# A change to a kernel

A Trainium2 kernel in raw Bass. Each change is traced through the code before it is run; then its result is given, and at the end why.

## The inputs

The reference program's inputs, by name, type and shape:

~~~text
L0_attn_x: float32 [1, 2048, 512]
L0_attn_w_qkv: float32 [512, 1536]
L0_attn_w_out: float32 [512, 512]
L0_attn_q_gain: float32 [16]
L0_ffn_gate_w: float32 [512, 8]
L0_ffn_w_gate: float32 [8, 512, 352]
L0_ffn_w_up: float32 [8, 512, 352]
L0_ffn_w_down: float32 [8, 352, 512]
L0_ffn_sw_gate: float32 [512, 704]
L0_ffn_sw_up: float32 [512, 704]
L0_ffn_sw_down: float32 [704, 512]
~~~

## The kernel

This version passes the check below. Parts that the changes do not touch are left out, as marked.

~~~python
from contextlib import ExitStack
import numpy as np
import concourse.bass as bass
import concourse.mybir as mybir
F32 = mybir.dt.float32
F32R = mybir.dt.float32r
BF16 = mybir.dt.bfloat16
I32 = mybir.dt.int32
U32 = mybir.dt.uint32
ALU = mybir.AluOpType
ACT = mybir.ActivationFunctionType
AX = mybir.AxisListType.X
P = 128
T, D = 2048, 512
NT, KC = T // P, D // P
HEADS, HD = 16, 32
HG = 4
NG = HEADS // HG
CH = 512
NC, TPC = T // CH, CH // P
E, TOPK, FH, FS = 8, 2, 352, 704
MAX_TILES = TOPK * T // P + E - 1
UNIT_EPS, LN_EPS = 1e-6, 1e-5
MASKED = -1.0e30
RSQRT_GUESS = float(0x5F3759DF)
# ... lines 26 to 56 stand in the diff
def step_of(slot):
    i = max(n for n in range(NC) if STEP_AT[n] <= slot)
    return i, slot - STEP_AT[i]
def build(nc, x, w_qkv, w_out, q_gain, gate_w, w_gate, w_up, w_down, sw_gate, sw_up, sw_down,
          rope_cos, rope_sin, numbers, out):
    with ExitStack() as ctx:
        def sem(name):
            return ctx.enter_context(nc.semaphore(name))
        BASE = -(-nc.sbuf_base // 32) * 32
        TOP = 229344
        def at(name, offset, shape, dt):
            size = int(np.prod(shape[1:])) * (2 if dt == BF16 else 4)
            assert BASE + offset + size <= TOP, (name, offset, size)
            return nc.alloc_sbuf_tensor_at(name, shape, dt, offset=BASE + offset)
        xT_h = at("xT_h", 0, [P, KC, T], F32R)
        xT_l = at("xT_l", 32768, [P, KC, T], F32R)
        k_stack = at("k_stack", 65536, [P, HG, T], F32R)
        q_stack = at("q_stack", 98304, [P, 2, HG, CH], F32R)
        v_sb = at("v_sb", 114688, [P, NT, P], F32)
        wqkv_h = at("wqkv_h", 122880, [P, KC, 3 * P], F32R)
        wqkv_l = at("wqkv_l", 129024, [P, KC, 3 * P], F32R)
        probs = at("probs", 135168, [P, 4, HG, CH], F32)
        x_in = at("x_in", 135168, [P, 4, D], F32)
        key_sum = at("key_sum", 167936, [P, HG, CH], F32)
        qk = at("qk", 176128, [P, 2, TPC, HG, HD], F32)
# ... lines 82 to 88 stand in the diff
        sin = at("sin", 204800, [P, NC, TPC, HD // 2], F32)
        ident = at("ident", 208896, [P, P], F32)
        ident_r = at("ident_r", 206848, [P, P], F32R)
        ident_b = at("ident_b", 209408, [P, P], BF16)
        mask_b = at("mask_b", 209664, [P, P], BF16)
        ones = at("ones", 209920, [P, HD], F32)
# ... lines 95 to 97 left out
        sq_sum = at("sq_sum", 210208, [P, 2, TPC, HG], F32)
        inv_norm = at("inv_norm", 210464, [P, 2, TPC, HG], F32)
        newton = at("newton", 210592, [P, 2, TPC, HG], F32)
        shift_now = at("shift_now", 212128, [P, 2], F32)
        inv_col = at("inv_col", 210720, [P, CH // 32], F32)
        scores = ctx.enter_context(nc.psum_tensor("scores", [P, 2, 2, CH], F32))
# ... lines 104 to 109 stand in the diff
        x_loaded = [sem(f"x_loaded{n}") for n in range(4)]
        x_turned, xT_high, xT_low = sem("x_turned"), sem("xT_high"), sem("xT_low")
        w_loaded, w_high, w_low = sem("w_loaded"), sem("w_high"), sem("w_low")
        qkv_done, qkv_copied = sem("qkv_done"), sem("qkv_copied")
# ... lines 114 to 121 stand in the diff
        y_copied, y_ready = sem("y_copied"), sem("y_ready")
        y_stored = [sem(f"y_stored{n}") for n in range(2)]
        x1T_h = at("x1T_h", 0, [P, KC, T], F32R)
        x1T_l = at("x1T_l", 32768, [P, KC, T], F32R)
        x1 = at("x1", 65536, [P, NT, D], F32)
        x_res = at("x_res", 193536, [P, 4, D], F32)
        rows = at("rows", 106496, [P, 4, D], F32)
        y_raw = at("y_raw", 114688, [P, 4, NG, P], F32)
        wo_l = at("wo_l", 122880, [P, NG, D], F32R)
        gw_raw = at("gw_raw", 131072, [P, KC, E], F32)
        gw_split = at("gw_split", 131200, [P, KC, 2 * E], F32R)
        wo_raw = at("wo_raw", 176128, [P, NG, D], F32)
# ... lines 134 to 138 left out
        GATE, UP, DOWN = 0, 2 * KC * FH, 4 * KC * FH
# ... lines 140 to 145 left out
        stage = at("stage", 201728, [P, 2, D], F32)
# ... lines 147 to 155 left out
        before = at("before", R0 + 4096, [P, 2, NT, E], F32)
# ... lines 157 to 163 left out
        tiles_of = at("tiles_of", 206240, [P, E], F32)
# ... lines 165 to 232 left out
        RAW_AT = [0, KC * FH, 2 * KC * FH]
# ... lines 234 to 253 left out
        def load_y(sp, t):
            sp.dma_start(y_of(t), y_dram[:, :, t * P:(t + 1) * P].rearrange("g p t -> p g t")).then_inc(y_loaded[t % 4], 16)
            sp.dma_start(x_of(t), x_rows[t * P:(t + 1) * P, :]).then_inc(y_loaded[t % 4], 16)
        def load_piece(sp, lot, piece):
# ... lines 258 to 261 left out
            src, to = weights_of(lot)[piece], raw[:, RAW_AT[piece]:]
            if piece < 2:
                sp.dma_start(to[:, 0:KC * FH].rearrange("p (k n) -> p k n", k=KC), src.rearrange("(k p) n -> p k n", p=P)).then_inc(ffn_loaded[piece], 16)
            else:
                sp.dma_start(to[:, 0:2 * D].rearrange("p (k n) -> p k n", k=2), src[0:2 * P].rearrange("(k p) n -> p k n", p=P)).then_inc(ffn_loaded[piece], 16)
                sp.dma_start(to[0:FH - 2 * P, 2 * D:3 * D], src[2 * P:FH]).then_inc(ffn_loaded[piece], 16)
        def tail_sync(sp):
            sp.wait_ge(pv_done, SLOTS * NG)
            for n in range(2):
                sp.wait_ge(y_stored[n], 16 * NC * NG // 2)
            for t in range(TPC, NT):
# ... lines 273 to 277 left out
                if t == 2 * TPC - 1:
                    sp.wait_ge(sums_done, len(ADDING) * NG)
# ... lines 280 to 283 left out
            def store_half(t):
                sp.wait_ge(down_read, t + 1)
                sp.dma_start(half_dram[t * P:(t + 1) * P, :], stage[:, t % 2]).then_inc(half_stored[t % 2], 16)
# ... lines 287 to 314 left out
        def tail_tensor(pe):
            pe.wait_ge(wo_high, 2)
            pe.wait_ge(wo_low, 2)
            for t in range(NT):
# ... lines 319 to 322 left out
                for m, (ys, ws) in enumerate(((y_h, wo_h), (y_l, wo_h), (y_h, wo_l))):
                    for g in range(NG):
                        mm = nc.tensor.matmul(z_ps[t % 2], ys[:, t % 2, g, :], ws[:, g, :],
                                              start=(m == 0 and g == 0), stop=(m == 2 and g == NG - 1))
                mm.then_inc(projected, 1)
# ... lines 328 to 356 left out
        def pe_tile(pe, j, half, odd):
# ... lines 358 to 367 left out
            if has_last(j):
# ... lines 369 to 371 left out
                for k, (k0, kn) in enumerate(HC):
                    mm = nc.tensor.transpose(ht_ps[0:kn, k * P:(k + 1) * P], hidden[:, k0:k0 + kn], ident[:])
# ... lines 374 to 380 left out
        def pe_tile_down(pe, j):
# ... lines 382 to 386 left out
            for m, (hs, low) in enumerate(((ht_h, 0), (ht_l, 0), (ht_h, 1))):
                for k, (k0, kn) in enumerate(HC):
                    mm = nc.tensor.matmul(out_tile[:], hs[0:kn, k, :], moving(slot_before, DOWN + (low * 3 + k) * D, D, kn),
                                          start=(m == 0 and k == 0), stop=(m == 2 and k == 2))
            mm.then_inc(tile_done, 1)
        def tile_product(to, slot, first):
            for m, (xs, low) in enumerate(((xt_h, 0), (xt_l, 0), (xt_h, 1))):
                for k in range(KC):
                    mm = nc.tensor.matmul(to[:, 0:FH], xs[:, k, :], moving(slot, first + (low * KC + k) * FH, FH),
                                          start=(m == 0 and k == 0), stop=(m == 2 and k == KC - 1))
            return mm
        def turn_x_tile(pe, i, half, odd):
# ... lines 399 to 406 left out
            for k in range(KC):
                mm = nc.tensor.transpose(xt_ps[:, k * P:(k + 1) * P], x_tile[:, odd, k * P:(k + 1) * P], ident[:])
            mm.then_inc(xs_turned, 1)
        def pe_turn_x1(pe, s):
# ... lines 411 to 413 left out
            for k in range(KC):
                mm = nc.tensor.transpose(x1T_ps[s % 2][:, k * P:(k + 1) * P], x1[:, s, k * P:(k + 1) * P], ident[:])
            mm.then_inc(x1_turned, 1)
        def pe_logits(pe, s):
# ... lines 418 to 420 left out
            for m, (xs, n) in enumerate(((x1T_h, 2 * E), (x1T_l, E))):
                for k in range(KC):
                    mm = nc.tensor.matmul(logits_ps[:, first:first + n], xs[:, k, s * P:(s + 1) * P], gw_split[:, k, 0:n],
                                          start=(m == 0 and k == 0), stop=(m == 1 and k == KC - 1))
            mm.then_inc(logits_done, 1)
        def moving(slot, first, n, rows_=P):
            return ffn_w[0:rows_, bass.ds(slot, 1), first:first + n].rearrange("p a n -> p (a n)")
        def pe_shared(pe, half):
# ... lines 429 to 434 left out
            for c in range(NC + 1):
                for hc, (h0, hn) in enumerate(HC):
                    b = half * NC + c
                    if c < NC:
# ... lines 439 to 441 left out
                        for which, at_ in enumerate((GATE, UP)):
                            for m, (xs, low) in enumerate(((x1T_h, 0), (x1T_l, 0), (x1T_h, 1))):
                                for k in range(KC):
                                    mm = nc.tensor.matmul(scores[0:hn, which, n % 2, :], stationary(slot, at_, low, k, h0, hn),
# ... lines 446 to 469 left out
                    if hc == 0 and c:
# ... lines 471 to 473 left out
                        for tt in range(TPC):
# ... lines 475 to 477 left out
                            for m, (hs, low) in enumerate(((hid_h, 0), (hid_l, 0), (hid_h, 1))):
                                for k, (k0, kn) in enumerate(HC):
                                    first = DOWN + (low * 3 + k) * D
                                    mm = nc.tensor.matmul(bank[n % 2][:], hs[0:kn, k, tt * P:(tt + 1) * P], ffn_w[0:kn, slot, first:first + D],
                                                          start=(m == 0 and k == 0), stop=(m == 2 and k == 2))
                            mm.then_inc(down_done, 1)
        def tail_scalar(act):
# ... lines 485 to 490 left out
            for t in range(NT + 2):
# ... lines 492 to 495 left out
                if t in LOT0_HIGH_AT:
                    piece = LOT0_HIGH_AT.index(t)
                    act.wait_ge(ffn_loaded[piece], 16 if piece < 2 else 32)
                    if piece == 0:
                        act.wait_ge(pv_done, SLOTS * NG)
# ... lines 501 to 510 left out
        def act_split_x(act, i, odd):
# ... lines 512 to 516 left out
            nc.scalar.copy(xt_h[:], xt_ps.rearrange("p (k n) -> p k n", k=KC)).then_inc(xt_high, 1)
            if not isinstance(i, int) or i + 2 < MAX_TILES:
                act.dma_start(x_tile[:, odd], xs_dram[bass.ds((i + 2) * P, P), :]).then_inc(xs_loaded[odd], 16)
        def act_tile(act, j, half, odd):
# ... lines 521 to 525 left out
            if has_last(j):
# ... lines 527 to 530 left out
                nc.scalar.copy(ht_h[0:FH - 2 * P, 2], ht_ps[0:FH - 2 * P, 2 * P:3 * P]).then_inc(ht_high, 1)
            if has_next(j):
                act_split_x(act, j + 1, 1 - odd)
            if has_last(j):
# ... lines 535 to 540 left out
                nc.scalar.copy(y_tile[:, 1 - odd], out_tile[:]).then_inc(tile_copied, 1)
                act.wait_ge(tile_copied, j)
                act.dma_start(ys_dram[bass.ds((j - 1) * P, P), :], y_tile[:, 1 - odd]).then_inc(ys_stored[1 - odd], 16)
        def act_norm(act, c, src, done, tiles=TPC):
            act.wait_ge(ln_ready, c + 1 if done is x1_ready else NC + c + 1)
# ... lines 546 to 551 left out
        def act_shared(act, half):
            for c in range(NC):
                b = half * NC + c
                for hc, (h0, hn) in enumerate(HC):
# ... lines 556 to 567 left out
                    nc.scalar.copy(hid_h[0:hn, hc], silu[0:hn, n % 2]).then_inc(hid_high, 1)
# ... lines 569 to 578 left out
        def layernorm(n, c):
# ... lines 580 to 582 left out
            nc.vector.tensor_scalar(var_eps[:], moments[:, :, 1], LN_EPS, None, ALU.add).then_inc(ln_steps, 1)
# ... lines 584 to 596 left out
        def tail_vector(dve):
            for t in range(NT + 2):
                if t < NT:
# ... lines 600 to 604 left out
                    nc.vector.tensor_tensor(rows[:, t % 4], z_ps[t % 2], x_of(t), ALU.add).then_inc(res_added, 1)
                    dve.wait_ge(res_added, t + 1)
                    nc.vector.bn_stats(stats[:, t % TPC], rows[:, t % 4]).then_inc(ln_steps, 1)
# ... lines 608 to 625 left out
            for i in range(TPC // 2, TPC):
                t = NT - TPC + i
                nc.vector.tensor_scalar(x1[:, t], x1[:, t], moments[:, i, 0:1], rstd[:, i:i + 1],
                                        ALU.subtract, ALU.mult).then_inc(last_ready, 1)
        def dve_split_x(dve, i):
            dve.wait_ge(xt_high, i + 1)
            nc.vector.tensor_tensor(xt_l[:], xt_ps.rearrange("p (k n) -> p k n", k=KC), xt_h[:].bitcast(F32),
                                    ALU.subtract).then_inc(xt_low, 1)
        def dve_tile(dve, j, half, odd):
            if has_last(j):
# ... lines 636 to 638 left out
                nc.vector.tensor_tensor(ht_l[0:FH - 2 * P, 2], ht_ps[0:FH - 2 * P, 2 * P:3 * P],
                                        ht_h[0:FH - 2 * P, 2].bitcast(F32), ALU.subtract).then_inc(ht_low, 1)
# ... lines 641 to 652 left out
        def dve_x1T(dve, s):
            dve.wait_ge(x1T_high, s + 1)
            nc.vector.tensor_tensor(x1T_l[:, :, s * P:(s + 1) * P],
                                    x1T_ps[s % 2].rearrange("p (k n) -> p k n", k=KC),
                                    x1T_h[:, :, s * P:(s + 1) * P].bitcast(F32), ALU.subtract).then_inc(x1T_low, 1)
        def dve_shared(dve, half):
            for c in range(NC):
                b = half * NC + c
                for hc, (h0, hn) in enumerate(HC):
# ... lines 662 to 667 left out
                    nc.vector.tensor_tensor(hid_l[0:hn, hc], silu[0:hn, n % 2], hid_h[0:hn, hc].bitcast(F32), ALU.subtract).then_inc(hid_low, 1)
# ... lines 669 to 679 left out
                for tt in range(TPC):
                    n = 4 * b + tt
                    dve.wait_ge(down_done, n + 1)
                    if half == 0:
                        if n >= 2:
                            dve.wait_ge(half_stored[n % 2], 16 * (n // 2))
                        nc.vector.tensor_copy(stage[:, n % 2], bank[n % 2][:]).then_inc(down_read, 1)
                    else:
                        t = n - NT
                        nc.vector.tensor_tensor(x1[:, t], bank[n % 2][:], x1[:, t], ALU.add).then_inc(down_read, 1)
                        dve.wait_ge(down_read, n + 1)
                        nc.vector.bn_stats(stats[:, tt], x1[:, t]).then_inc(ln_steps, 1)
        def add_extras(dve, t):
            dve.wait_ge(gathered[t % 4], 32 * (t // 4 + 1))
            dve.wait_ge(half_added, t + 1)
            for k in range(TOPK):
                nc.vector.scalar_tensor_tensor(x1[:, t], extra[:, t % 4, 1 + k], weight[:, k, t:t + 1], x1[:, t],
                                               ALU.mult, ALU.add).then_inc(extras_added, 1)
# ... lines 698 to 702 left out
        step = [0]
        def done(inst):
            inst.then_inc(router_steps, 1)
            step[0] += 1
            nc.vector.wait_ge(router_steps, step[0])
        def router(dve, part):
            ve = nc.vector
# ... lines 710 to 720 left out
            elif part == 1:
# ... lines 722 to 726 left out
                for k in range(TOPK):
                    done(ve.tensor_tensor(chosen[:, k], tile_numbers[:, 0:E].unsqueeze(1).broadcast_to(wide),
                                          top_float[:, :, k:k + 1].broadcast_to(wide), ALU.is_equal))
                done(ve.tensor_tensor(chosen_b[:], chosen[:, 0], chosen[:, 1], ALU.add))
                assert step[0] == CHOSEN_STEPS
            elif part == 2:
                dve.wait_ge(counted, 1)
                done(ve.tensor_copy(total[:], counts_ps[:, NT * E:2 * NT * E].rearrange("p (t e) -> p t e", e=E)))
                src = total[:]
                for n, far in enumerate((1, 2, 4, 8)):
                    to = before[:, n % 2]
                    done(ve.tensor_copy(to[:, 0:far], src[:, 0:far]))
# ... lines 739 to 745 stand in the diff
                src = tiles_of[:]
                for n, far in enumerate((1, 2, 4)):
                    to = tile_end[:, n % 2]
                    done(ve.tensor_copy(to[:, 0:far], src[:, 0:far]))
                    done(ve.tensor_tensor(to[:, far:E], src[:, far:E], src[:, 0:E - far], ALU.add))
                    src = to
                done(ve.tensor_tensor(tile_start[:], src, tiles_of[:], ALU.subtract))
                done(ve.scalar_tensor_tensor(place[:], tile_start[:].unsqueeze(1).broadcast_to(wide), float(P), before[:, 0], ALU.mult, ALU.add))
                done(ve.tensor_tensor(place[:], place[:], counts_ps[:, 0:NT * E].rearrange("p (t e) -> p t e", e=E), ALU.add))
                for k in range(TOPK):
                    done(ve.tensor_tensor(product[:], chosen[:, k], place[:], ALU.mult))
# ... lines 757 to 778 left out
        def split_piece(pool, lot, piece):
# ... lines 780 to 782 left out
            for src, (high, low) in areas:
                one = ones[0:src.shape[0], 0:1].broadcast_to(list(src.shape))
                last = nc.gpsimd.tensor_tensor(high, src, one, ALU.mult)
            last.then_inc(ffn_high, 1)
            pool.wait_ge(ffn_high, m + 1)
            for src, (high, low) in areas:
                last = nc.gpsimd.tensor_tensor(low, src, high.bitcast(F32), ALU.subtract)
# ... lines 790 to 795 stand in the diff
            nc.gpsimd.tensor_tensor(wo_l[:], wo_raw[:], wo_h[:].bitcast(F32), ALU.subtract).then_inc(wo_low, 1)
            nc.gpsimd.tensor_tensor(gw_split[:, :, E:2 * E], gw_raw[:], gw_split[:, :, 0:E].bitcast(F32), ALU.subtract).then_inc(wo_low, 1)
        def tail_gpsimd(pool):
            for t in range(NT):
                pool.wait_ge(y_high, t + 1)
                if t >= 2:
                    pool.wait_ge(projected, t - 1)
                nc.gpsimd.tensor_tensor(y_l[:, t % 2], y_of(t), y_h[:, t % 2].bitcast(F32), ALU.subtract).then_inc(y_low, 1)
# ... lines 804 to 828 left out
            for t in range(NT):
# ... lines 830 to 835 left out
                nc.gpsimd.tensor_tensor(x1[:, t], x1[:, t], extra[:, t % 4, 0], ALU.add).then_inc(half_added, 1)
        x_rows = x.rearrange("b s d -> (b s) d")
        block = ctx.enter_context(nc.Block())
        def later(g):
            return not isinstance(g, int) or g > 0
# ... lines 841 to 857 left out
        def _(sp):
            for t in range(NT):
# ... lines 860 to 862 left out
                if t == 3:
                    load_w(sp, 0)
                    sp.dma_start(tile_numbers[:], numbers.rearrange("(a h) -> a h", a=1).broadcast_to([P, MAX_TILES])).then_inc(numbers_loaded, 16)
                    for to, of in ((cos, rope_cos), (sin, rope_sin)):
                        for c in range(NC):
                            sp.dma_start(to[:, c], of[c * CH:(c + 1) * CH, :].rearrange("(t p) f -> p t f", p=P)).then_inc(tables_loaded, 16)
# ... lines 869 to 890 stand in the diff
        def pe_project(g, c, tt):
            n = 4 * (NC * g + c) + tt
            if tt == 0 and c == 0:
                nc.tensor.wait_ge(w_high, g + 1)
            if later(g) or c or tt:
                nc.tensor.wait_ge(qkv_copied, n)
            tok = slice((TPC * c + tt) * P, (TPC * c + tt + 1) * P)
            for m, (xs, ws) in enumerate(((xT_h, wqkv_h), (xT_l, wqkv_h), (xT_h, wqkv_l))):
                if tt == 0 and c == 0 and m == 2:
                    nc.tensor.wait_ge(w_low, g + 1)
                for k in range(KC):
# ... lines 902 to 927 stand in the diff
                    nc.tensor.wait_ge(exp_done, 2 * n + p - 1)
                for hh in range(2):
                    h = 2 * p + hh
                    diagonal = j >= TPC * i
                    mm = nc.tensor.matmul(scores[:, p, hh, lo:CH], k_stack[0:3 * HD, h, j * P:(j + 1) * P],
                                          q_stack[0:3 * HD, i % 2, h, lo:CH], start=True, stop=not diagonal)
                    if diagonal:
                        mm = nc.tensor.matmul(scores[:, p, hh, lo:lo + P], ident_b[:], mask_b[:],
                                              start=False, stop=True)
                mm.then_inc(scores_ready, 1)
        def pe_values(g, slot):
            i, j = step_of(slot)
            n, step = SLOTS * g + slot, NC * g + i
# ... lines 941 to 943 left out
            if j == 0 and (later(g) or i):
                nc.tensor.wait_ge(y_copied, step)
            lo = max(0, (j - TPC * i) * P)
            last = TPC * (i + 1) - 1
            if slot in DIRECT:
                first = min(DIRECT & set(range(STEP_AT[i], STEP_AT[i + 1]))) == slot
                if first and (later(g) or i):
                    nc.tensor.wait_ge(sums_read, step)
# ... lines 952 to 954 left out
            for h in range(HG):
                mm = nc.tensor.matmul(y_ps[HD * h:HD * (h + 1), lo:CH],
                                      v_sb[:, j, HD * h:HD * (h + 1)], probs[:, slot % 4, h, lo:CH],
                                      start=(j == 0), stop=(j == last))
            mm.then_inc(pv_done, 1)
        def pe_sums(g, i):
            nc.tensor.wait_ge(sum_dve, added(g, STEP_AT[i + 1] - 1))
            nc.tensor.wait_ge(sum_pool, added(g, STEP_AT[i + 1] - 1))
            for h in range(HG):
                mm = nc.tensor.matmul(sums_ps[HD * h:HD * (h + 1), :], ones[:], key_sum[:, h, :], start=False, stop=False)
            mm.then_inc(sums_done, 1)
        @block.tensor
        def _(pe):
            pe.wait_ge(consts_ready, 1)
            for t in range(NT):
# ... lines 970 to 972 left out
                for k in range(KC):
                    mm = nc.tensor.transpose(scores[:, (t % 4) // 2, t % 2, k * P:(k + 1) * P],
                                             x_in[:, t % 4, k * P:(k + 1) * P], ident[:])
                mm.then_inc(x_turned, 1)
                if 0 <= t - FIRST_AFTER < TPC:
                    pe.wait_ge(xT_low, TPC)
                    pe.wait_ge(xT_high, TPC)
                    pe.wait_ge(ident_ready, 1)
# ... lines 981 to 1004 stand in the diff
        def act_copy_qkv(g, c, tt):
            C = NC * g + c
# ... lines 1007 to 1014 stand in the diff
            rows = qkv_ps[:, 0:2 * P].rearrange("p (w h d) -> p w h d", w=2, h=HG)
            nc.scalar.copy(qk[:, :, tt], rows)
            if tt == 0 and (later(g) or c):
                nc.scalar.wait_ge(q_roped, 2 * C)
                nc.scalar.wait_ge(k_roped, 2 * C)
            nc.scalar.activation(squares[:, :, tt], rows, ACT.Square)
# ... lines 1021 to 1033 stand in the diff
            if later(g) or i >= 2:
                nc.scalar.wait_ge(y_stored[i % 2], 16 * (NC // 2 * g + i // 2))
            nc.scalar.copy(y_norm[:, i % 2, :], y_ps[:]).then_inc(y_copied, 1)
        def act_exp(g, slot):
            i, j = step_of(slot)
            n = SLOTS * g + slot
            lo = max(0, (j - TPC * i) * P)
            if not later(g) and slot == 3:
                nc.scalar.wait_ge(zero_filled, 16)
            if not later(g) and slot == 0:
                nc.scalar.wait_ge(x_turned, NT)
            if later(g) or slot >= 4:
                nc.scalar.wait_ge(pv_done, n - 3)
                before = added(g if slot >= 4 else g - 1, (slot - 4) % SLOTS)
                if later(g) or before:
                    nc.scalar.wait_ge(sum_dve, before)
                    nc.scalar.wait_ge(sum_pool, before)
            for p in range(2):
                nc.scalar.wait_ge(scores_ready, 2 * n + p + 1)
                nc.scalar.activation(probs[:, slot % 4, 2 * p:2 * p + 2, lo:CH], scores[:, p, :, lo:CH], ACT.Exp,
                                     bias=shift_now[:, p:p + 1]).then_inc(exp_done, 1)
        @block.scalar
        def _(act):
            for t in range(NT):
                act.wait_ge(x_turned, t + 1)
                nc.scalar.copy(xT_h[:, :, t * P:(t + 1) * P],
# ... lines 1060 to 1068 stand in the diff
                else:
                    act.wait_ge(exp_done, 2 * SLOTS * g)
                nc.scalar.copy(shift_now[:], shift[:, bass.ds(2 * g, 2)]).then_inc(shift_copied, 1)
                act.wait_ge(shift_copied, g + 1)
                for slot in range(SLOTS):
                    act_exp(g, slot)
                    if slot in STEP_AT and (slot or later(g)):
                        i = STEP_AT.index(slot)
                        act_copy_y(g if i else g - 1, (i - 1) % NC)
# ... lines 1078 to 1084 stand in the diff
        def dve_split_w(g):
            nc.vector.wait_ge(w_loaded, 48 * (g + 1))
            if later(g):
                nc.vector.wait_ge(qkv_done, 16 * g)
            nc.vector.tensor_copy(wqkv_h[:], wqkv_raw[:]).then_inc(w_high, 1)
        def dve_rsqrt(out, work, arg, ready, steps):
            n = steps
            for do in range(2):
                if do == 0:
                    nc.vector.tensor_scalar(out.bitcast(I32), arg.bitcast(I32), 1, None, ALU.arith_shift_right).then_inc(ready, 1)
                else:
                    nc.vector.tensor_scalar(out.bitcast(I32), out.bitcast(I32), -1.0, RSQRT_GUESS, ALU.mult, ALU.add).then_inc(ready, 1)
                n += 1
                nc.vector.wait_ge(ready, n)
            for _ in range(3):
                nc.vector.scalar_tensor_tensor(work, out, -0.5, out, ALU.mult, ALU.mult).then_inc(ready, 1)
                nc.vector.wait_ge(ready, n + 1)
                nc.vector.tensor_tensor(work, work, arg, ALU.mult).then_inc(ready, 1)
                nc.vector.wait_ge(ready, n + 2)
                nc.vector.scalar_tensor_tensor(out, work, 1.5, out, ALU.add, ALU.mult).then_inc(ready, 1)
                nc.vector.wait_ge(ready, n + 3)
                n += 3
        def dve_norms(g, c):
            C = NC * g + c
            nc.vector.wait_ge(qkv_copied, 4 * (C + 1))
            nc.vector.tensor_reduce(sq_sum[:], squares[:], AX, ALU.add).then_inc(norm_steps, 1)
            nc.vector.wait_ge(norm_steps, 13 * C + 1)
            nc.vector.tensor_scalar(sq_sum[:], sq_sum[:], UNIT_EPS, None, ALU.add).then_inc(norm_steps, 1)
            nc.vector.wait_ge(norm_steps, 13 * C + 2)
            if later(g) or c:
                nc.vector.wait_ge(normed, C)
            dve_rsqrt(inv_norm[:], newton[:], sq_sum[:], norm_steps, 13 * C + 2)
            nc.vector.tensor_tensor(inv_norm[:, 0], inv_norm[:, 0],
                                    gain[:, bass.ds(HG * g, HG)].unsqueeze(1).broadcast_to([P, TPC, HG]),
                                    ALU.mult).then_inc(inv_normed, 1)
            nc.vector.wait_ge(inv_normed, C + 1)
            rows = qk[:].rearrange("p w t h d -> p (w t h) d")
            nc.vector.tensor_tensor(rows, rows, inv_norm[:].rearrange("p w t h -> p (w t h)").unsqueeze(2)
                                    .broadcast_to([P, 2 * TPC * HG, HD]), ALU.mult).then_inc(normed, 1)
            rotate(nc.vector, 0, C, c, q_products, q_roped)
        def rotate(engine, which, C, c, products, done):
            half, shape = HD // 2, [P, TPC, HG // 2, HD // 2]
            even, prod = qk[:, which, :, 0::2, :], rope_prod[:, which]
            first, second = even[:, :, :, 0:half], even[:, :, :, half:HD]
            cs, sn = [table[:, c].unsqueeze(2).broadcast_to(shape) for table in (cos, sin)]
            engine.wait_ge(normed, C + 1)
            engine.tensor_tensor(prod[:, 0], first, cs, ALU.mult)
            engine.tensor_tensor(prod[:, 1], second, sn, ALU.mult)
            engine.tensor_tensor(prod[:, 2], first, sn, ALU.mult)
            engine.tensor_tensor(prod[:, 3], second, cs, ALU.mult).then_inc(products, 1)
# ... lines 1135 to 1161 stand in the diff
            lo = max(0, (j - TPC * i) * P)
            nc.vector.wait_ge(exp_done, 2 * n + 2)
            if later(g) or added(g, slot) > 1:
                nc.vector.wait_ge(sum_dve, added(g, slot) - 1)
            if slot == first_added(i):
                if later(g) or i > ADDING[0]:
                    nc.vector.wait_ge(sums_done, sums_before(g, i))
                nc.vector.tensor_copy(key_sum[:, 0:3, :], probs[:, slot % 4, 0:3, :]).then_inc(sum_dve, 1)
            else:
                nc.vector.tensor_tensor(key_sum[:, 0:3, lo:CH], key_sum[:, 0:3, lo:CH], probs[:, slot % 4, 0:3, lo:CH],
                                        ALU.add).then_inc(sum_dve, 1)
        def dve_outputs(g, i):
            step = NC * g + i
            nc.vector.wait_ge(pv_done, SLOTS * g + STEP_AT[i + 1])
            if later(g) or i:
                nc.vector.wait_ge(y_ready, step)
            nc.vector.transpose(inv_sum[:], sums_ps[:]).then_inc(sums_read, 1)
            nc.vector.wait_ge(sums_read, step + 1)
            nc.vector.reciprocal(inv_col[:], inv_sum[:].rearrange("p (b n) -> p b n", n=32)[:, :, 0]).then_inc(sums_inverted, 1)
            nc.vector.wait_ge(sums_inverted, 2 * step + 1)
            nc.vector.transpose(inv_sum[:], inv_col[:].unsqueeze(2).broadcast_to([P, CH // 32, 32])).then_inc(sums_inverted, 1)
            nc.vector.wait_ge(sums_inverted, 2 * step + 2)
            nc.vector.wait_ge(y_copied, step + 1)
            nc.vector.tensor_tensor(y_norm[:, i % 2, :], y_norm[:, i % 2, :], inv_sum[:], ALU.mult).then_inc(y_ready, 1)
        @block.vector
        def _(dve):
            dve.wait_ge(consts_ready, 1)
            nc.vector.tensor_copy(ident_r[:], ident[:]).then_inc(ident_ready, 1)
            for t in range(NT):
                dve.wait_ge(xT_high, t + 1)
                nc.vector.tensor_tensor(xT_l[:, :, t * P:(t + 1) * P],
                                        scores[:, (t % 4) // 2, t % 2, :].rearrange("p (k n) -> p k n", k=KC),
                                        xT_h[:, :, t * P:(t + 1) * P].bitcast(F32), ALU.subtract).then_inc(xT_low, 1)
                if t == 3:
                    dve_split_w(0)
                if t == NORM_AFTER:
# ... lines 1198 to 1201 left out
                    dve.wait_ge(shift_steps, 2)
                    pairs = gain_abs[:].rearrange("p (a b) -> p a b", b=2)
                    nc.vector.tensor_tensor(shift[:], pairs[:, :, 0], pairs[:, :, 1], ALU.max).then_inc(shift_steps, 1)
                    dve.wait_ge(shift_steps, 3)
                    nc.vector.tensor_scalar(shift[:], shift[:], EXP_SAFE, 0.0, ALU.subtract, ALU.max).then_inc(shift_steps, 1)
# ... lines 1207 to 1222 stand in the diff
                    if slot not in DIRECT:
                        dve_add_keys(g, slot)
# ... lines 1225 to 1232 stand in the diff
            dve_outputs(NG - 1, NC - 1)
            tail_vector(dve)
        def pool_split_w(g):
            nc.gpsimd.wait_ge(w_high, g + 1)
            nc.gpsimd.tensor_tensor(wqkv_l[:], wqkv_raw[:], wqkv_h[:].bitcast(F32), ALU.subtract).then_inc(w_low, 1)
        def pool_rotate(g, c):
            rotate(nc.gpsimd, 1, NC * g + c, c, k_products, k_roped)
        def pool_add_keys(g, slot):
            i, j = step_of(slot)
            n = SLOTS * g + slot
# ... lines 1243 to 1249 left out
            if slot == first_added(i):
                nc.gpsimd.tensor_tensor(key_sum[:, 3, :], new, ones[:, 0:1].broadcast_to([P, CH]), ALU.mult).then_inc(sum_pool, 1)
            else:
                nc.gpsimd.tensor_tensor(key_sum[:, 3, lo:CH], key_sum[:, 3, lo:CH], new, ALU.add).then_inc(sum_pool, 1)
# ... lines 1254 to 1305 left out
~~~

## The check

Each version is built for the chip and then run in the instruction-level simulator with its race detector on. The run must end, and the outputs must be finite and agree with the reference within bounds. A version can fail by a data race, a semaphore race, a deadlock, NaN or inf, wrong values, a read of memory that it has not written, or a refusal by the build. The simulator fills memory that was never written with NaN and refuses most reads of bytes that still belong to an earlier tile.

## Change 1, to the kernel above

~~~diff
--- before.py
+++ after.py
@@ -26,31 +26,32 @@
 EXP_SAFE = 80.0
 STEP_AT = [0, 4, 12, 24, 40]
 SLOTS = STEP_AT[-1]
-PROJECT_AT = {(2, 0): 0, (2, 1): 1, (2, 2): 3, (2, 3): 4,
+PROJECT_AT = {(2, 0): 1, (2, 1): 2, (2, 2): 3, (2, 3): 4,
               (3, 0): 7, (3, 1): 9, (3, 2): 10, (3, 3): 11,
               (0, 0): 25, (0, 1): 26, (0, 2): 27, (0, 3): 28,
               (1, 0): 32, (1, 1): 32, (1, 2): 34, (1, 3): 35}
-NORMALISE_AT = {(2, 0): 4, (2, 1): 5, (2, 2): 7,
-                (3, 0): 11, (3, 1): 13, (3, 2): 15,
-                (0, 0): 29, (0, 1): 30, (0, 2): 30,
-                (1, 0): 36, (1, 1): 37, (1, 2): 39}
-TURN_AT = {(2, 0): 8, (2, 1): 9, (2, 2): 10, (2, 3): 11,
-           (3, 0): 17, (3, 1): 18, (3, 2): 19, (3, 3): 20,
-           (0, 0): 32, (0, 1): 33, (0, 2): 34, (0, 3): 35,
-           (1, 0): 0, (1, 1): 1, (1, 2): 2, (1, 3): 3}
+NORMALISE_AT = {(2, 0): 5, (2, 1): 6,
+                (3, 0): 11, (3, 1): 13,
+                (0, 0): 29, (0, 1): 30,
+                (1, 0): 36, (1, 1): 37}
+TURN_AT = {(2, 0): 8, (2, 1): 9,
+           (3, 0): 15, (3, 1): 16,
+           (0, 0): 31, (0, 1): 32,
+           (1, 0): 38, (1, 1): 39}
+LOAD_W_AT = 18
 SPLIT_W_AT = 22
 SPLIT_WO_AT = 26
 DIRECT = set(range(STEP_AT[1])) | {4, 5, 6, 10, 11, 14, 15, 23, 28, 29, 30, 36, 38, 39}
 ADDING = [i for i in range(NC) if any(n not in DIRECT for n in range(STEP_AT[i], STEP_AT[i + 1]))]
-NORM_AFTER, SPLIT_AFTER = 7, 11
+NORM_AFTER = 7
 FIRST_AFTER = 5
-LATE_AT = {(False, 2, 1): 0}
 def first_added(i):
     return min(n for n in range(STEP_AT[i], STEP_AT[i + 1]) if n not in DIRECT)
 def work_at(table, slot, g):
+    if table is TURN_AT and isinstance(g, int) and g == 0 and slot == 0:
+        for which in range(2):
+            yield 0, 1, which
     for (c, part), at in table.items():
-        if isinstance(g, int) and g == 0 and c in (1, 2) and at < 4 and table is not NORMALISE_AT:
-            at = LATE_AT.get((table is TURN_AT, c, part), at)
         ahead = c < 2 and slot >= STEP_AT[3]
         if at == slot and (not isinstance(g, int) or g + ahead < NG):
             yield g + ahead, c, part
@@ -82,7 +83,8 @@
         squares = at("squares", 180224, [P, 2, TPC, HG, HD], F32)
         rope_prod = at("rope_prod", 180224, [P, 2, 4, TPC, HG // 2, HD // 2], F32)
         wqkv_raw = at("wqkv_raw", 176128, [P, KC, 3 * P], F32)
-        split = at("split", 184320, [P, 2, TPC, HG, 3, HD], F32R)
+        turned_h = at("turned_h", 184320, [P, 2, CH], F32R)
+        turned_l = at("turned_l", 188416, [P, 2, CH], F32R)
         y_norm = at("y_norm", 196608, [P, 2, CH], F32)
         inv_sum = at("inv_sum", 200704, [P, CH], F32)
         cos = at("cos", 202752, [P, NC, TPC, HD // 2], F32)
@@ -104,6 +106,7 @@
         bank = [ctx.enter_context(nc.psum_tensor(f"bank{n}", [P, CH], F32)) for n in range(4)]
         y_ps, sums_ps, qkv_ps, turn_ps = bank
         y_dram = nc.dram_tensor("y_scratch", [NG, P, T], F32, kind="Internal").ap()
+        turn_dram = nc.dram_tensor("turn_scratch", [NC, 2, 2, P, CH], F32, kind="Internal").ap()
         consts_ready, ident_ready, mask_filled = sem("consts_ready"), sem("ident_ready"), sem("mask_filled")
         tables_loaded = sem("tables_loaded")
         shift_steps, shift_copied = sem("shift_steps"), sem("shift_copied")
@@ -114,8 +117,9 @@
         norm_steps, inv_normed, sums_inverted = sem("norm_steps"), sem("inv_normed"), sem("sums_inverted")
         normed = sem("normed")
         q_products, k_products, q_roped, k_roped = sem("q_products"), sem("k_products"), sem("q_roped"), sem("k_roped")
-        split_high, split_low = sem("split_high"), sem("split_low")
-        turned, q_ready, k_ready = sem("turned"), sem("q_ready"), sem("k_ready")
+        turned, turn_high, turn_low = sem("turned"), sem("turn_high"), sem("turn_low")
+        turn_stored = [sem(f"turn_stored{n}") for n in range(2)]
+        q_stacked, k_stacked = sem("q_stacked"), sem("k_stacked")
         scores_ready, exp_done, pv_done = sem("scores_ready"), sem("exp_done"), sem("pv_done")
         sum_dve, sum_pool = sem("sum_dve"), sem("sum_pool")
         sums_done, sums_read = sem("sums_done"), sem("sums_read")
@@ -739,7 +743,7 @@
                     done(ve.tensor_tensor(to[:, far:NT], src[:, far:NT], src[:, 0:NT - far], ALU.add))
                     src = to
                 done(ve.tensor_tensor(before[:, 0], before[:, 1], total[:], ALU.subtract))
-                done(ve.tensor_scalar(tiles_of[:], before[:, 1, NT - 1], P - 1.0, None, ALU.add))
+                done(ve.tensor_scalar(tiles_of[:], before[:, 1, NT - 1], 1.0, P - 1.0, ALU.max, ALU.add))
                 done(ve.tensor_copy(tiles_int[:], tiles_of[:]))
                 done(ve.tensor_scalar(tiles_int[:], tiles_int[:], 7, None, ALU.arith_shift_right))
                 done(ve.tensor_copy(tiles_of[:], tiles_int[:]))
@@ -790,6 +794,8 @@
             last.then_inc(ffn_low, 1)
         def pool_split_wo(pool):
             pool.wait_ge(wo_loaded, 32)
+            for which in range(2):
+                pool.wait_ge(turn_stored[which], 32 * NC * NG)
             nc.gpsimd.tensor_tensor(wo_h[:], wo_raw[:], ones[:, 0:1].unsqueeze(2).broadcast_to([P, NG, D]), ALU.mult).then_inc(wo_high, 1)
             nc.gpsimd.tensor_tensor(gw_split[:, :, 0:E], gw_raw[:], ones[:, 0:1].unsqueeze(2).broadcast_to([P, KC, E]), ALU.mult).then_inc(wo_high, 1)
             pool.wait_ge(wo_high, 2)
@@ -869,22 +875,49 @@
                     sp.dma_start(gain[:], q_gain.rearrange("(a h) -> a h", a=1).broadcast_to([P, HEADS])).then_inc(tables_loaded, 16)
             sp.wait_ge(zero_made, 1)
             sp.dma_start(xs_dram.rearrange("(j p) d -> p j d", p=P), zeros[:].unsqueeze(1).broadcast_to([P, MAX_TILES, D])).then_inc(zero_filled, 16)
+            def stack(g, c, which):
+                C = NC * g + c
+                n = 2 * C + which
+                stacked, to = ((q_stacked, q_stack[:, c % 2]), (k_stacked, k_stack[:, :, c * CH:(c + 1) * CH]))[which]
+                parts = ((0, 0, 1), (0, 1, 0))[which]
+                sp.wait_ge(turn_high, n + 1)
+                sp.dma_start(turn_dram[c, which, 0], turned_h[:, which].bitcast(F32)).then_inc(turn_stored[which], 16)
+                sp.wait_ge(turn_low, n + 1)
+                sp.dma_start(turn_dram[c, which, 1], turned_l[:, which].bitcast(F32)).then_inc(turn_stored[which], 16)
+                if C:
+                    sp.wait_ge(stacked, 48 * C)
+                if which and g:
+                    sp.wait_ge(scores_ready, 2 * (SLOTS * (g - 1) + STEP_AT[3] + TPC * (c + 1)))
+                if not which and (g or c >= 2):
+                    there = g if c >= 2 else g - 1
+                    sp.wait_ge(scores_ready, 2 * (SLOTS * there + STEP_AT[(c - 2) % 4 + 1]))
+                sp.wait_ge(turn_stored[which], 32 * (C + 1))
+                for s, part in enumerate(parts):
+                    sp.dma_start(to[s * HD:(s + 1) * HD].bitcast(F32),
+                                 turn_dram[c, which, part].rearrange("(h d) n -> d h n", d=HD)).then_inc(stacked, 16)
+            def store_y(g, i):
+                step = NC * g + i
+                sp.wait_ge(y_ready, step + 1)
+                sp.dma_start(y_dram[g, :, i * CH:(i + 1) * CH], y_norm[:, i % 2, :]).then_inc(y_stored[i % 2], 16)
             def group(g):
-                for i in range(NC):
-                    if i == 2:
-                        sp.wait_ge(split_high, 4 * g + 4)
-                        sp.wait_ge(split_low, 2 * (4 * g + 4))
+                for slot in range(SLOTS):
+                    for gg, c, which in work_at(TURN_AT, slot, g):
+                        stack(gg, c, which)
+                    if slot in STEP_AT and slot:
+                        store_y(g, STEP_AT.index(slot) - 1)
+                    if slot == LOAD_W_AT:
+                        sp.wait_ge(turned, 2 * (4 * g + 4))
                         if has_following(g):
                             load_w(sp, g + 1)
                         else:
                             sp.dma_start(wo_raw[:], w_out.rearrange("(g p) n -> p g n", p=P)).then_inc(wo_loaded, 16)
                             sp.dma_start(gw_raw[:], gate_w.rearrange("(k p) n -> p k n", p=P)).then_inc(wo_loaded, 16)
-                            sp.wait_ge(y_stored[0], 16 * (NC * g + i) // 2)
+                            sp.wait_ge(y_stored[0], 16 * (NC * g + 2) // 2)
                             for t in range(TPC):
                                 load_y(sp, t)
-                    step = NC * g + i
-                    sp.wait_ge(y_ready, step + 1)
-                    sp.dma_start(y_dram[g, :, i * CH:(i + 1) * CH], y_norm[:, i % 2, :]).then_inc(y_stored[i % 2], 16)
+                store_y(g, NC - 1)
+            for which in range(2):
+                stack(0, 0, which)
             for g in range(NG):
                 group(g)
             tail_sync(sp)
@@ -902,26 +935,25 @@
                     mm = nc.tensor.matmul(qkv_ps[:, 0:3 * P], xs[:, k, tok], ws[:, k, :],
                                           start=(m == 0 and k == 0), stop=(m == 2 and k == KC - 1))
             mm.then_inc(qkv_done, 1)
-        def pe_turn(g, c, h, which):
+        def pe_turn(g, c, which):
             C = NC * g + c
-            if h == 0 and which:
-                nc.tensor.wait_ge(split_high, C + 1)
-                nc.tensor.wait_ge(split_low, 2 * (C + 1))
-            if not which:
-                nc.tensor.wait_ge(k_ready, 4 * C + h + 1)
-            elif later(g) or c or h:
-                nc.tensor.wait_ge(q_ready, 4 * C + h)
+            if which == 0:
+                nc.tensor.wait_ge(q_roped, 2 * (C + 1))
+            else:
+                nc.tensor.wait_ge(k_roped, 2 * (C + 1))
+            if later(g) or c or which:
+                nc.tensor.wait_ge(turn_low, 2 * C + which)
             for tt in range(TPC):
-                mm = nc.tensor.matmul(turn_ps[0:3 * HD, tt * P:(tt + 1) * P],
-                                      split[:, which, tt, h, :, :].rearrange("p s d -> p (s d)"), ident_r[:],
-                                      start=True, stop=True)
+                mm = nc.tensor.transpose(turn_ps[:, tt * P:(tt + 1) * P],
+                                         qk[:, which, tt].rearrange("p h d -> p (h d)"), ident[:])
             mm.then_inc(turned, 1)
         def pe_scores(g, slot):
             i, j = step_of(slot)
             n = SLOTS * g + slot
             if j == 0:
-                nc.tensor.wait_ge(q_ready, 4 * (NC * g + i + 1))
-                nc.tensor.wait_ge(k_ready, 4 * (NC * g + i + 1))
+                nc.tensor.wait_ge(q_stacked, 48 * (NC * g + i + 1))
+            if j == TPC * i:
+                nc.tensor.wait_ge(k_stacked, 48 * (NC * g + i + 1))
             lo = max(0, (j - TPC * i) * P)
             for p in range(2):
                 if later(g) or slot:
@@ -981,24 +1013,19 @@
                     pe_project(0, 0, t - FIRST_AFTER)
             pe.wait_ge(xT_low, NT)
             pe.wait_ge(xT_high, NT)
-            for h in range(HG):
-                pe_turn(0, 0, h, 1)
-                pe_turn(0, 0, h, 0)
-                pe_project(0, 1, h)
+            for which in range(2):
+                pe_turn(0, 0, which)
+            for tt in range(TPC):
+                pe_project(0, 1, tt)
             def group(g):
                 for slot in range(SLOTS):
                     pe_scores(g, slot)
                     for work in work_at(PROJECT_AT, slot, g):
                         pe_project(*work)
-                    turns = list(work_at(TURN_AT, slot, g))
-                    for n, work in enumerate(turns):
-                        pe_turn(*work, 1)
-                        if n + 1 < len(turns):
-                            pe_turn(*work, 0)
+                    for work in work_at(TURN_AT, slot, g):
+                        pe_turn(*work)
                     if slot or later(g):
                         pe_values(g if slot else g - 1, (slot - 1) % SLOTS)
-                    for work in turns[-1:]:
-                        pe_turn(*work, 0)
             each_group(pe, group)
             pe_values(NG - 1, SLOTS - 1)
             tail_tensor(pe)
@@ -1007,8 +1034,7 @@
             n = 4 * C + tt
             nc.scalar.wait_ge(qkv_done, n + 1)
             if tt == 0 and (later(g) or c):
-                nc.scalar.wait_ge(split_high, C)
-                nc.scalar.wait_ge(split_low, 2 * C)
+                nc.scalar.wait_ge(turned, 2 * C)
             if tt == 0 and c == 0:
                 nc.scalar.wait_ge(w_high, g + 1)
                 nc.scalar.wait_ge(w_low, g + 1)
@@ -1021,13 +1047,12 @@
             if later(g):
                 nc.scalar.wait_ge(pv_done, SLOTS * (g - 1) + STEP_AT[3] + 4 * c + tt + 1)
             nc.scalar.copy(v_sb[:, TPC * c + tt, :], qkv_ps[:, 2 * P:3 * P]).then_inc(qkv_copied, 1)
-        def act_copy_q(g, c, h):
+        def act_turn_high(g, c, which):
             C = NC * g + c
-            nc.scalar.wait_ge(turned, 8 * C + 2 * h + 2)
-            if h == 0 and (later(g) or c >= 2):
-                there = g if c >= 2 else g - 1
-                nc.scalar.wait_ge(scores_ready, 2 * (SLOTS * there + STEP_AT[(c - 2) % 4 + 1]))
-            nc.scalar.copy(q_stack[0:3 * HD, c % 2, h, :], turn_ps[0:3 * HD, :]).then_inc(q_ready, 1)
+            nc.scalar.wait_ge(turned, 2 * C + which + 1)
+            if later(g) or c:
+                nc.scalar.wait_ge(turn_stored[which], 32 * C)
+            nc.scalar.copy(turned_h[:, which], turn_ps[:]).then_inc(turn_high, 1)
         def act_copy_y(g, i):
             step = NC * g + i
             nc.scalar.wait_ge(pv_done, SLOTS * g + STEP_AT[i + 1])
@@ -1060,9 +1085,10 @@
                                scores[:, (t % 4) // 2, t % 2, :].rearrange("p (k n) -> p k n", k=KC)).then_inc(xT_high, 1)
                 if 0 <= t - FIRST_AFTER < TPC:
                     act_copy_qkv(0, 0, t - FIRST_AFTER)
-            for h in range(HG):
-                act_copy_q(0, 0, h)
-                act_copy_qkv(0, 1, h)
+            for which in range(2):
+                act_turn_high(0, 0, which)
+            for tt in range(TPC):
+                act_copy_qkv(0, 1, tt)
             def group(g):
                 if not later(g):
                     nc.scalar.wait_ge(shift_steps, 5)
@@ -1078,7 +1104,7 @@
                     for work in work_at(PROJECT_AT, slot, g):
                         act_copy_qkv(*work)
                     for work in work_at(TURN_AT, slot, g):
-                        act_copy_q(*work)
+                        act_turn_high(*work)
             each_group(act, group)
             act_copy_y(NG - 1, NC - 1)
             tail_scalar(act)
@@ -1135,27 +1161,11 @@
             engine.wait_ge(products, C + 1)
             engine.tensor_tensor(first, prod[:, 0], prod[:, 1], ALU.subtract).then_inc(done, 1)
             engine.tensor_tensor(second, prod[:, 2], prod[:, 3], ALU.add).then_inc(done, 1)
-        def dve_split(g, c):
-            C = NC * g + c
-            nc.vector.wait_ge(q_roped, 2 * (C + 1))
-            nc.vector.wait_ge(k_roped, 2 * (C + 1))
-            if later(g) or c:
-                nc.vector.wait_ge(turned, 8 * C)
-            rows = [qk[:, w].rearrange("p t h d -> p (t h) d") for w in range(2)]
-            parts = [split[:, w].rearrange("p t h s d -> p (t h) s d") for w in range(2)]
-            twice = [r.unsqueeze(2).broadcast_to([P, TPC * HG, 2, HD]) for r in rows]
-            nc.vector.tensor_copy(parts[0][:, :, 0:2, :], twice[0])
-            nc.vector.tensor_copy(parts[1][:, :, 0::2, :], twice[1]).then_inc(split_high, 1)
-            nc.vector.wait_ge(split_high, C + 1)
-            for w, low in ((0, 2), (1, 1)):
-                nc.vector.tensor_tensor(parts[w][:, :, low, :], rows[w], parts[w][:, :, 0, :].bitcast(F32),
-                                        ALU.subtract).then_inc(split_low, 1)
-        def dve_copy_k(g, c, h):
-            C = NC * g + c
-            nc.vector.wait_ge(turned, 8 * C + 2 * h + 1)
-            if later(g) and h == 0:
-                nc.vector.wait_ge(scores_ready, 2 * (SLOTS * (g - 1) + STEP_AT[3] + TPC * (c + 1)))
-            nc.vector.tensor_copy(k_stack[0:3 * HD, h, c * CH:(c + 1) * CH], turn_ps[0:3 * HD, :]).then_inc(k_ready, 1)
+        def dve_turn_low(g, c, which):
+            n = 2 * (NC * g + c) + which
+            nc.vector.wait_ge(turn_high, n + 1)
+            nc.vector.tensor_tensor(turned_l[:, which], turn_ps[:], turned_h[:, which].bitcast(F32),
+                                    ALU.subtract).then_inc(turn_low, 1)
         def dve_add_keys(g, slot):
             i, j = step_of(slot)
             n = SLOTS * g + slot
@@ -1207,16 +1217,13 @@
                     dve.wait_ge(shift_steps, 4)
                     nc.vector.tensor_scalar(shift[:], shift[:], -1.0, None, ALU.mult).then_inc(shift_steps, 1)
                     dve_norms(0, 0)
-                if t == SPLIT_AFTER:
-                    dve_split(0, 0)
-            for h in range(HG):
-                dve_copy_k(0, 0, h)
+            for which in range(2):
+                dve_turn_low(0, 0, which)
             dve_norms(0, 1)
-            dve_split(0, 1)
             def group(g):
                 for slot in range(SLOTS):
                     for work in work_at(TURN_AT, slot, g):
-                        dve_copy_k(*work)
+                        dve_turn_low(*work)
                     if slot in STEP_AT and (slot or later(g)):
                         i = STEP_AT.index(slot)
                         dve_outputs(g if i else g - 1, (i - 1) % NC)
@@ -1225,8 +1232,6 @@
                     for gg, c, stage in work_at(NORMALISE_AT, slot, g):
                         if stage == 0:
                             dve_norms(gg, c)
-                        if stage == 2:
-                            dve_split(gg, c)
                     if slot == SPLIT_W_AT and has_following(g):
                         dve_split_w(g + 1)
             each_group(dve, group)
~~~

### Trace

1. Hunks in order.
 - Tables: `PROJECT_AT` moves (2,0) and (2,1) to slots 1 and 2. `NORMALISE_AT` loses stage 2. `TURN_AT` now has two parts per chunk. `LOAD_W_AT = 18` is new, and `work_at` adds turns (0,1,0) and (0,1,1) at slot 0 of group 0.
 - Buffers: `split` goes; `turned_h` and `turned_l` (SBUF) and `turn_dram` (DRAM) come.
 - Semaphores: split_*, q_ready and k_ready go; turn_high, turn_low, turn_stored[2], q_stacked and k_stacked come.
 - `tiles_of`: max with 1, then add 127.
 - `pool_split_wo`: two waits on turn_stored.
 - SP: `stack`, `store_y`, and a group that runs over slots.
 - PE: `pe_turn` becomes fp32 transposes into `turn_ps`, and `pe_scores` has new waits.
 - ACT: `act_copy_qkv` waits on `turned`, and `act_turn_high` is new.
 - DVE: `dve_turn_low` replaces dve_split and dve_copy_k.

2. Space. `turned_h` is 2*512*4 = 4096 bytes, 184320 to 188416, and `turned_l` ends at 192512. The old `split` ended at 184320 + 12288 = 196608, so the new pair sits inside its area. `rope_prod` is 4096 bytes and ends at 184320. `wqkv_raw` ends at 182272 and `wo_raw` at 184320. No printed main-phase buffer overlaps the pair.

3. Tile count. Does a minimum of one tile per expert exceed MAX_TILES = 32 + 7 = 39? With one empty expert, the other seven share 4096 rows and take at most 32 + 6 = 38 tiles, and the empty one adds 1, giving 39. More empty experts do not raise that. The bound holds.

4. Layout through DRAM. The transpose of `qk[:, which, tt]` gives rows (h d) and columns of tokens. `rearrange("(h d) n -> d h n", d=HD)` gives [32, 4, 512], the shape of `to[s*HD:(s+1)*HD]`. Query parts (0,0,1) against key parts (0,1,0) give hh + hl + lh over 96 rows, which is the intended split product. Both DMA sides are bitcast to F32, so there is no cast on the SP queue. The Trainium skill allows a cast only on DMAs issued from GpSimd.

5. Does a read of `turn_dram` follow its write? The same queue does not order two DMAs, as the Trainium skill's DMA page says. `sp.wait_ge(turn_stored[which], 32 * (C + 1))` stands before the three stacking DMAs, and 32*(C+1) is the full sum of every store so far, so no partial count meets it.

6. Reuse of the staging buffers. `act_turn_high` waits `turn_stored[which]` at 32*C before writing `turned_h`, so both stores of the previous chunk have landed. The second of those was issued after turn_low, so DVE's read of `turned_h` is finished too. `dve_turn_low` waits turn_high for this chunk and inherits that order. `turn_ps` is rewritten only after `turn_low >= 2*C + which`.

7. Reuse of the stacks.
 - For k chunk c in group g, the count is 2*(40(g-1) + 24 + 4(c+1)), the end of the last slot of group g-1 that reads that chunk.
 - For q with c = 2, the count is 2*(40g + 4); with c = 3 it is 2*(40g + 12).
 - For q with c = 1 of the next group, it is all 40 slots. SP reaches that at slot 38, and PE can finish slot 39's scores without it.
 - The readers wait 48*(step+1), and for k at `j == TPC * i`, which is where that chunk is first read.

8. Opening of group 0, counting `turned`. Before the group, `pe_turn(0,0,0)` and `pe_turn(0,0,1)` bring it to 2. `act_copy_qkv(0,1,0)` waits `turned >= 2*1`, which is met. At slot 0 the two extra turns bring it to 4. `act_copy_qkv(0,2,0)` at slot 1 waits 2*2 = 4. ACT issues its two `act_turn_high` in slot 0, ahead of that wait, so PE can make both turns. Slot 1 proceeds.

9. The middle of group 0: chunk 3. `PROJECT_AT` keeps (3,0) at 7, while `TURN_AT` has (2,0) at 8 and (2,1) at 9. Is the new wait reachable? At slot 7, ACT runs `act_exp(0,7)`, then `act_copy_qkv(0,3,0)`. That has tt = 0 and c = 3, so C = 3 and the line is `nc.scalar.wait_ge(turned, 2 * C)`, a wait for 6. The count then stands at 4. It becomes 5 by `pe_turn(0,2,0)` at slot 8 and 6 by `pe_turn(0,2,1)` at slot 9.

10. Can PE reach slot 9's turn while ACT stands there?
 - ACT has finished the exps of slots 0 to 7, so exp_done = 16.
 - PE slot 8, n = 8: `pe_scores` waits 2*8 + 0 - 1 = 15 and then 16. Both are met.
 - `pe_turn(0,2,0)` waits q_roped and k_roped at 6 and turn_low at 4. Chunk 2's norms are at slot 5, before the block, and turn_low is 4 from slot 0. `turned` becomes 5. `pe_values(7)` needs slot 7's exps, which exist.
 - PE slot 9, n = 9: `pe_scores` comes first in the loop body and waits `exp_done >= 2*9 + 0 - 1 = 17`. The 17th increment is the first half of `act_exp(0,8)`, which ACT issues only after slot 7's copies. PE stops here.
 - `pe_turn(0,2,1)` stands after `pe_scores(0,9)` in PE's order, so `turned` stays at 5.

11. Could another engine break this cycle? `turned` is incremented only in `pe_turn` and exp_done only in `act_exp`. ACT waits for turned = 6, PE for exp_done = 17, and each increment stands behind the other's wait. DVE stands at slot 8 in `dve_turn_low(0,2,0)` for turn_high 5, and SP in `stack(0,2,0)` for the same. Both are further back on ACT. The removed waits were on split_high and split_low, met by DVE at slot 7 through (2,2), which needed no later PE slot. The replacement needs a PE turn two slots later.

12. A second place: (1,0) and (1,1) are both projected at slot 32, and chunk (0,1) of the next group is turned at slot 32 after the projections. ACT's copy for (1,0) waits for that turn, while `pe_project` for (1,1) waits `qkv_copied` of (1,0). The same kind of cycle stands there, later.

13. Other waits: in `pool_split_wo`, 32 * 16 = 512 equals all the stores of one `which`. The last stack is at slot 16 of the last group, so that wait would close. `load_w` at slot 18 waits `turned` 2*(4g+4), after the last reads of `qk` for the group. The destinations of the early `load_y` are not printed.

14. Weighing. No data race or bad read appears in the printed lines before slot 7. The cycle in steps 9 to 11 comes from program order on ACT and PE and holds on every schedule, so it should be met first, in group 0, with the slot 32 cycle behind it. The forecast is that the run stops with ACT waiting on `turned` and PE on `exp_done`.

Verdict before the run: it deadlocks (chance of passing: 3 in 100).

### Result

The version deadlocked.

~~~text
DeadlockException: Deadlock detected!
simulate(): machine quiescent with 42 timeline(s) still parked — deadlock:
  core 0 I-11805: parked on SemWait { wait: SyncWait { sync_type: semaphore, id: 134, ant_name: Some("exp_done"), wait_mode: sem_ge_imm, wait_value: Some(18), wait_reg: None }, receive_overhead_ns: 8 }
  core 0 I-1238: parked on SemWait { wait: SyncWait { sync_type: semaphore, id: 134, ant_name: Some("exp_done"), wait_mode: sem_ge_imm, wait_value: Some(17), wait_reg: None }, receive_overhead_ns: 29 }
~~~

## Trying a fix

Steps 9 to 11 found it: the `exp_done` wait for 17 is PE's in `pe_scores(0, 9)`; the 18 is likely Pool's for slot 8. Projections must follow the previous chunk's turns on `qk`. Step 12 names the same fault at slot 32, mended too.

~~~diff
--- before.py
+++ after.py
@@ -28,7 +28,7 @@
 SLOTS = STEP_AT[-1]
 PROJECT_AT = {(2, 0): 1, (2, 1): 2, (2, 2): 3, (2, 3): 4,
-              (3, 0): 7, (3, 1): 9, (3, 2): 10, (3, 3): 11,
+              (3, 0): 9, (3, 1): 10, (3, 2): 10, (3, 3): 11,
               (0, 0): 25, (0, 1): 26, (0, 2): 27, (0, 3): 28,
-              (1, 0): 32, (1, 1): 32, (1, 2): 34, (1, 3): 35}
+              (1, 0): 32, (1, 1): 33, (1, 2): 34, (1, 3): 35}
 NORMALISE_AT = {(2, 0): 5, (2, 1): 6,
                 (3, 0): 11, (3, 1): 13,
~~~

At slots 9 and 32 PE now projects one piece and then makes the last turn without needing that piece's copy, so ACT's wait on `turned` closes. Two pieces at slot 10 only need ACT's copies there. All copies still precede the norms at 11 and 36, and no buffer or count moves. The remaining risk is a fault in left-out lines or later phases that the run never reached. Chance of passing: 84 in 100.

The patched version passed the check.

The pass confirms that the run now completes; it was not made on a chip. The patch cures the fault and keeps the single `qk`, but (3,0) is projected two slots later and two pieces share slot 10. Two wordings are off. "Projections must follow the previous chunk's turns": `pe_project` writes `qkv_ps`, so only ACT's copy must. "ACT's copies there": (3,1) waits for the slot 9 copy. The slot 32 edit was not tested alone. The failing message prints two of the 42 parked waits: ACT's wait on `turned` is read from the code, and giving the 18 to Pool rests on left-out lines.

## Why change 1 failed

The rule comes from the code: each engine runs its stream in program order, so two engines that each wait for an increment standing behind the other's wait never move.

Before the change, ACT waited for `split_high` and `split_low`. `dve_split` supplied them at slot 7 and needed no later PE slot, so these lines could not close such a cycle.

A chip would hang too: the Trainium skill's page on debugging hangs lists unsatisfiable semaphore waits as a cause (not run).

The trace in hindsight. The forecast was right, by the real cause, and steps 9 to 11 decided it. One wording in step 4 is off: only the SBUF sides are bitcast, since `turn_dram` is declared F32; its conclusion that there is no cast holds. Step 10 is wrong that `pe_turn(0,2,0)` waits for `k_roped`: with `which` 0 it waits for `q_roped` and `turn_low`, and `k_roped` belongs to the turn with `which` 1. The cycle does not depend on this. Step 10's claim about `pe_values(7)` rests partly on left-out wait lines; PE parked at slot 9's scores means it got past them. The second cycle in step 12 follows from the code, but the failing run stopped before it. In the patched version (1,1) is projected at slot 33, so PE reaches chunk 0's last turn at slot 32 without ACT's copy of (1,0), and that cycle is gone.

To carry over. When a buffer-reuse wait changes to a semaphore raised by another engine later in a slot schedule, place wait and increment in each engine's program order, and check that the incrementing engine, up to that increment, needs nothing, directly or through another engine, that the waiter issues after its wait.
